# A change to a kernel

A Trainium2 kernel in Tile for eight cores. Each change is traced through the code before it is run; then its result is given, and at the end why.

## The inputs

From the reference program:

~~~python
kernel_name = 'mk_adj_resnorm_d4_adj_256_89f9fb'
~~~

The reference program's inputs, by name, type and shape, before any split over the cores:

~~~text
x: bfloat16 [16, 1024, 256]
adj: bfloat16 [16, 1024, 1024]
L0_gnn_W_q: bfloat16 [256, 256]
L0_gnn_W_k: bfloat16 [256, 256]
L0_gnn_W_v: bfloat16 [256, 256]
L0_gnn_W_e: bfloat16 [8, 1]
L0_gnn_W_o: bfloat16 [256, 256]
L1_gnn_gamma: bfloat16 [256]
L1_gnn_beta: bfloat16 [256]
L1_gnn_W_self: bfloat16 [256, 256]
L1_gnn_W_neigh: bfloat16 [256, 256]
L2_gnn_W_rel: bfloat16 [256, 256]
L2_gnn_b_rel: bfloat16 [256]
L2_gnn_W_root: bfloat16 [256, 256]
L2_gnn_ln_gamma: bfloat16 [256]
L2_gnn_ln_beta: bfloat16 [256]
L3_gnn_eps: bfloat16 [1]
L3_gnn_W1: bfloat16 [256, 512]
L3_gnn_b1: bfloat16 [512]
L3_gnn_W2: bfloat16 [512, 256]
L3_gnn_b2: bfloat16 [256]
~~~

## The kernel

This version passes the check below.

~~~python
from collections import deque
from contextlib import ExitStack
import concourse.bass as bass
from concourse import mybir
from concourse.masks import make_identity
BF = mybir.dt.bfloat16
F32 = mybir.dt.float32
I32 = mybir.dt.int32
ACT = mybir.ActivationFunctionType
ALU = mybir.AluOpType
PSUM = bass.MemoryType.PSUM
BIG = 1e30
EPS = 1e-5
NB, T, D, H, HD = 2, 8, 256, 8, 32
IB = 256
DVE_HEADS = ((3,), (2, 3))
def input_shard_spec():
    ax = ("core_a", "core_b", "hbm")
    return {"x": (ax, None, None), "adj": (ax, None, None)}
def kernel(tc, ins, outs):
    with ExitStack() as es:
        _body(tc, tc.nc, ins, outs, es)
def _body(tc, nc, ins, outs, es):
    nc.scalar.preload_act_table_set("natural_log_exp_and_others")
    const = es.enter_context(tc.tile_pool(name="const", bufs=1))
    sb = es.enter_context(tc.tile_pool(name="sb", bufs=2))
    small = es.enter_context(tc.tile_pool(name="small", bufs=4))
    ps_ = es.enter_context(tc.tile_pool(name="ps", bufs=1, space=PSUM))
    def bank(shape, dt, tag="mm"):
        return ps_.tile(shape, dt, name=tag, tag=tag, bufs={"sc": 5, "mm": 2, "acc": 1}[tag])
    xnat = [const.tile([128, T, D], BF, name=f"x0_{b}") for b in range(NB)]
    nat = {}
    def load_x(b):
        nc.sync.dma_start(out=xnat[b][:], in_=ins["x"][b].rearrange("(p t) f -> p t f", t=T))
    def load_adj(b, c):
        nat[b, c] = sb.tile([128, 2, 1024], BF, name="nat", tag="nat", bufs=3)
        nc.sync.dma_start(out=nat[b, c][:], in_=ins["adj"][b].rearrange("(p t) j -> p t j", t=T)[:, 2 * c : 2 * c + 2, :])
    def load_w(name, kt, cols, eng):
        w = const.tile([128, kt, cols], BF, name="w_" + name)
        eng.dma_start(out=w[:], in_=ins[name].rearrange("(k p) o -> p k o", p=128))
        return w
    load_x(0)
    wk, wq, wv = (load_w("L0_gnn_W_" + c, 2, D, nc.scalar) for c in "kqv")
    load_adj(0, 0)
    we_b = const.tile([128, H], BF, name="we_b")
    nc.gpsimd.dma_start(out=we_b[:], in_=ins["L0_gnn_W_e"].rearrange("h o -> (o h)").partition_broadcast(128))
    ident = const.tile([128, 128], BF, name="ident")
    make_identity(nc, ident[:])
    load_adj(0, 1)
    wo = load_w("L0_gnn_W_o", 2, D, nc.sync)
    load_adj(0, 2)
    load_adj(0, 3)
    ones = const.tile([128, 1], BF, name="ones")
    nc.vector.memset(ones[:], 1.0)
    eps_t = const.tile([128, 1], F32, name="eps_t")
    nc.vector.memset(eps_t[:], EPS)
    vx = [const.tile([128, T, H, HD + 1], BF, name=f"vx{b}") for b in range(NB)]
    for b in range(NB):
        nc.gpsimd.memset(vx[b][:, :, :, HD : HD + 1], 1.0)
    wef = const.tile([128, H], F32, name="wef")
    neg = const.tile([128, H], F32, name="neg")
    sgn = const.tile([128, H], F32, name="sgn")
    negi = const.tile([1, H], I32, name="negi")
    diag = const.tile([128, H, 128], BF, name="diag")
    nc.vector.tensor_copy(out=wef[:], in_=we_b[:])
    nc.vector.tensor_scalar(out=neg[:], in0=wef[:], scalar1=0.0, scalar2=None, op0=ALU.is_lt)
    nc.vector.tensor_copy(out=negi[:], in_=neg[0:1, :])
    nc.vector.tensor_scalar(out=sgn[:], in0=neg[:], scalar1=-2.0, scalar2=1.0, op0=ALU.mult, op1=ALU.add)
    nc.vector.tensor_tensor(out=wef[:], in0=wef[:], in1=sgn[:], op=ALU.mult)
    nc.vector.tensor_scalar(out=wef[:], in0=wef[:], scalar1=1e-20, scalar2=None, op0=ALU.max)
    nc.vector.tensor_tensor(out=wef[:], in0=wef[:], in1=sgn[:], op=ALU.mult)
    wT = {}
    def w_transpose(nm, w, eng):
        ps = bank([128, 2, D], BF, "sc")
        for kt in range(2):
            for ot in range(2):
                nc.tensor.transpose(ps[:, kt, ot * 128 : (ot + 1) * 128], w[:, ot, kt * 128 : (kt + 1) * 128], ident[:])
        wT[nm] = const.tile([128, 2, D], BF, name=f"wT{nm}")
        eng(out=wT[nm][:], in_=ps[:])
    adjT = [const.tile([128, T, 1024], BF, name=f"adjT{b}") for b in range(NB)]
    qT = [const.tile([128, 2, 1024], BF, name=f"qT{b}") for b in range(NB)]
    kT = [const.tile([128, 2, 1024], BF, name=f"kT{b}") for b in range(NB)]
    s_in = [const.tile([128, T], F32, name=f"s_in{b}") for b in range(NB)]
    s_out = [const.tile([128, T], F32, name=f"s_out{b}") for b in range(NB)]
    apn = {}
    xT = [None] * NB
    def cp(e, out, in_):
        (nc.scalar.copy if e == "A" else nc.vector.tensor_copy)(out=out, in_=in_)
    def x_transpose(b, tag, e):
        xT[b] = sb.tile([128, 2, 1024], BF, name="xT", tag="xT", bufs=1)
        for f in range(2):
            ps = bank([128, 1024], BF, tag)
            for t in range(T):
                nc.tensor.transpose(ps[:, t * 128 : (t + 1) * 128], xnat[b][:, t, f * 128 : (f + 1) * 128], ident[:])
            cp(e[f], xT[b][:, f, :], ps[:])
    def proj(b, nm, hg, ih, tag, e):
        dst = (qT if nm == "q" else kT)[b]
        ps = bank([128, 512], F32, tag)
        sl = slice(ih * 512, (ih + 1) * 512)
        for k in range(2):
            nc.tensor.matmul(ps[:], wT[nm][:, k, hg * 128 : (hg + 1) * 128], xT[b][:, k, sl], start=(k == 0), stop=(k == 1))
        if nm == "k":
            cp(e, dst[:, hg, sl], ps[:])
        elif e == "A":
            nc.scalar.mul(out=dst[:, hg, sl], in_=ps[:], mul=HD**-0.5)
        else:
            nc.vector.tensor_scalar(out=dst[:, hg, sl], in0=ps[:], scalar1=HD**-0.5, scalar2=None, op0=ALU.mult)
    def vproj(b, j2, tag, e):
        ps = bank([128, 2, D], F32, tag)
        for u in range(2):
            for k in range(2):
                jt = j2 * 2 + u
                nc.tensor.matmul(ps[:, u, :], xT[b][:, k, jt * 128 : (jt + 1) * 128], wT["v"][:, k, :], start=(k == 0), stop=(k == 1))
        for u in range(2):
            cp(e, vx[b][:, j2 * 2 + u, :, 0:HD], ps[:, u, :].rearrange("p (h d) -> p h d", d=HD))
    def adj_tile(b, c, u, tag, e, pool_an):
        if u == 0:
            apn[b, c] = sb.tile([128, 2, T, IB], BF, name="apn", tag="apn", bufs=2)
        ps = bank([128, T, 128], BF, tag)
        for tj in range(T):
            nc.tensor.transpose(ps[:, tj, :], nat[b, c][:, u, bass.DynSlice(tj, 128, T)], ident[:])
        t = 2 * c + u
        cs = slice(t * 128, (t + 1) * 128)
        us = slice(u * 128, (u + 1) * 128)
        cp(e, adjT[b][:, :, cs], ps[:])
        m = sb.tile([128, T, 128], BF, name="msk", tag="msk", bufs=2)
        nc.vector.tensor_scalar(out=m[:], in0=adjT[b][:, :, cs], scalar1=0.0, scalar2=-BIG, op0=ALU.is_equal, op1=ALU.mult)
        nc.vector.tensor_tensor(out=apn[b, c][:, 0, :, us], in0=adjT[b][:, :, cs], in1=m[:], op=ALU.add)
        (nc.gpsimd if pool_an else nc.vector).tensor_tensor(out=apn[b, c][:, 1, :, us], in0=adjT[b][:, :, cs], in1=m[:], op=ALU.subtract)
    def degrees(b, c):
        ps = bank([128, T + 2], F32, "mm")
        n = 0
        for tj in range(T):
            for u in range(2):
                nc.tensor.matmul(ps[:, tj : tj + 1], nat[b, c][:, u, bass.DynSlice(tj, 128, T)], ones[:], start=(n == 0), stop=False, skip_group_check=True)
                n += 1
        for u in range(2):
            for jt in range(T):
                nc.tensor.matmul(ps[:, T + u : T + u + 1], adjT[b][:, jt, (2 * c + u) * 128 : (2 * c + u + 1) * 128], ones[:], start=False, stop=(n == 31), skip_group_check=True)
                n += 1
        if c == 0:
            nc.vector.tensor_copy(out=s_out[b][:], in_=ps[:, 0:T])
        else:
            nc.vector.tensor_tensor(out=s_out[b][:], in0=ps[:, 0:T], in1=s_out[b][:], op=ALU.add)
        inv_sqrt(s_in[b][:, 2 * c : 2 * c + 2], ps[:, T : T + 2], 1.0, 2)
    def inv_sqrt(dst, src, sg, n):
        z = small.tile([128, n], F32, name="z", tag=f"z{n}")
        nc.vector.tensor_scalar(out=z[:], in0=src, scalar1=0.0, scalar2=None, op0=ALU.is_equal)
        nc.vector.tensor_tensor(out=dst, in0=src, in1=z[:], op=ALU.add)
        nc.scalar.activation(out=dst, in_=dst, func=ACT.Ln)
        nc.scalar.activation(out=dst, in_=dst, func=ACT.Exp, scale=-0.5)
        nc.vector.tensor_scalar(out=z[:], in0=z[:], scalar1=-sg, scalar2=sg, op0=ALU.mult, op1=ALU.add)
        nc.vector.tensor_tensor(out=dst, in0=dst, in1=z[:], op=ALU.mult)
    att = {}
    rs = [const.tile([128, 4, 2, 2, 4], F32, name=f"rs{b}") for b in range(NB)]
    def attention(b):
        pend = deque()
        def av(n):
            while len(pend) > n:
                ib, hg, jp, r, p, acc = pend.popleft()
                for u in range(2):
                    for it in range(2):
                        first = jp == 0 and u == 0 and r == 0 and it == 0
                        last = jp == 3 and u == 1 and r == 3 and it == 1
                        if first:
                            acc.append(bank([128, 2, 4, HD + 1], F32, "acc"))
                        nc.tensor.matmul(acc[0][:, it, r, :], p[:, u, it * 128 : (it + 1) * 128], vx[b][:, jp * 2 + u, hg * 4 + r, :],
                                         start=first, stop=last, skip_group_check=True)
                if jp == 3 and r == 3:
                    w = rs[b][:, ib, hg, :, :]
                    nc.vector.reciprocal(out=w, in_=acc[0][:, :, :, HD])
                    nc.vector.tensor_tensor(out=att[b, ib][:, :, hg * 128 : (hg + 1) * 128].rearrange("p t (h d) -> p t h d", d=HD),
                                            in0=acc[0][:, :, :, 0:HD], in1=w.unsqueeze(3).to_broadcast([128, 2, 4, HD]), op=ALU.mult)
        for ib in range(4):
            isl = slice(ib * IB, (ib + 1) * IB)
            att[b, ib] = sb.tile([128, 2, D], BF, name="att", tag="att", bufs=3)
            for hg in range(2):
                acc = []
                for jp in range(4):
                    j0 = jp * 2
                    lag = len(pend)
                    sc = [None] * 4
                    def bias(r, sel):
                        return apn[b, ib][:, bass.ds(sel[hg * 4 + r], 1), j0 : j0 + 2, :].rearrange("p o j i -> p (o j) i")
                    for r in range(4):
                        sc[r] = bank([128, 2, IB], F32, "sc")
                        if r not in DVE_HEADS[b]:
                            nc.tensor.matmul(sc[r][:], diag[:, hg * 4 + r, :], bias(r, sel_pe), start=True, stop=False, skip_group_check=True)
                        if r < 3:
                            lag -= 1
                            av(max(lag, 2))
                    for u in range(2):
                        for r in range(4):
                            nc.tensor.matmul(sc[r][:, u, :], kT[b][32 * r : 32 * r + 32, hg, (j0 + u) * 128 : (j0 + u + 1) * 128],
                                             qT[b][32 * r : 32 * r + 32, hg, isl], start=(u == 0 and r in DVE_HEADS[b]), stop=(u == 1),
                                             tile_position=(32 * r, 0), skip_group_check=True)
                    av(2)
                    for r in range(4):
                        h = hg * 4 + r
                        if r in DVE_HEADS[b]:
                            nc.vector.scalar_tensor_tensor(out=sc[r][:], in0=bias(r, sel_dve), scalar=wef[:, h : h + 1], in1=sc[r][:], op0=ALU.mult, op1=ALU.add)
                    for r in range(4):
                        p = sb.tile([128, 2, IB], BF, name="P", tag="P", bufs=8)
                        nc.scalar.activation(out=p[:], in_=sc[r][:], func=ACT.Exp)
                        pend.append((ib, hg, jp, r, p, acc))
                    yield
        av(0)
        yield
    def ln(y, xo, xh=None, act=True):
        st = small.tile([128, 2, 6], F32, name="st", tag="st")
        mv = small.tile([128, 2, 2], F32, name="mv", tag="mv")
        rstd = small.tile([128, 2], F32, name="rstd", tag="rstd")
        nmr = small.tile([128, 2], F32, name="nmr", tag="nmr")
        for u in range(2):
            nc.vector.bn_stats(out=st[:, u, :], in_=y[:, u, :])
            nc.vector.bn_aggr(out=mv[:, u, :], in_=st[:, u, :])
        nc.scalar.activation(out=rstd[:], in_=mv[:, :, 1], func=ACT.Ln, bias=eps_t[:])
        nc.scalar.activation(out=rstd[:], in_=rstd[:], func=ACT.Exp, scale=-0.5)
        nc.vector.scalar_tensor_tensor(out=nmr[:], in0=mv[:, :, 0], scalar=-1.0, in1=rstd[:], op0=ALU.mult, op1=ALU.mult)
        for u in range(2):
            if act:
                nc.scalar.activation(out=xo[:, u, :], in_=y[:, u, :], func=ACT.Identity, scale=rstd[:, u : u + 1], bias=nmr[:, u : u + 1])
            else:
                nc.vector.tensor_scalar(out=xo[:, u, :], in0=y[:, u, :], scalar1=rstd[:, u : u + 1], scalar2=nmr[:, u : u + 1], op0=ALU.mult, op1=ALU.add)
        if xh is not None:
            r2 = small.tile([128, 2], F32, name="r2", tag="r2")
            nc.vector.tensor_tensor(out=r2[:], in0=rstd[:], in1=rstd[:], op=ALU.mult)
            nc.vector.tensor_tensor(out=r2[:], in0=r2[:], in1=mv[:, :, 1], op=ALU.mult)
            nc.scalar.activation(out=r2[:], in_=r2[:], func=ACT.Ln, bias=eps_t[:])
            nc.scalar.activation(out=r2[:], in_=r2[:], func=ACT.Exp, scale=-0.5)
            for u in range(2):
                nc.vector.tensor_scalar(out=xh[:, u, :], in0=xo[:, u, :], scalar1=r2[:, u : u + 1], scalar2=None, op0=ALU.mult)
    class Lazy(dict):
        def __init__(self, tag, shape, bufs):
            self.tag, self.shape, self.bufs = tag, shape, bufs
        def __missing__(self, b):
            self[b] = sb.tile(self.shape, BF, name=self.tag, tag=self.tag, bufs=self.bufs)
            return self[b]
    x1 = x2 = x3 = xo4 = Lazy("xs", [128, T, D], 2)
    hT = [Lazy("hT", [128, 2, 1024], 2)] * 2
    us = [Lazy("us", [128, T, D], 3) for _ in range(2)]
    W = {}
    def tsl(c):
        return slice(2 * c, 2 * c + 2)
    def to_T(b, l, c, src, g, be):
        ps = bank([128, 2, 256], BF)
        for f in range(2):
            for u in range(2):
                nc.tensor.transpose(ps[:, f, u * 128 : (u + 1) * 128], src[:, u, f * 128 : (f + 1) * 128], ident[:])
        for f in range(2):
            nc.vector.tensor_scalar(out=hT[l][b][:, f, c * 256 : (c + 1) * 256], in0=ps[:, f, :], scalar1=g[:, f : f + 1], scalar2=be[:, f : f + 1], op0=ALU.mult, op1=ALU.add)
    def post(b, c):
        ps = bank([128, 2, 256], BF)
        for f in range(2):
            for u in range(2):
                nc.tensor.transpose(ps[:, f, u * 128 : (u + 1) * 128], att[b, c][:, u, f * 128 : (f + 1) * 128], ident[:])
        aT = sb.tile([128, 2, 256], BF, name="aT", tag="aT")
        nc.vector.tensor_copy(out=aT[:], in_=ps[:])
        yield
        ps = bank([128, 2, D], F32)
        for u in range(2):
            for k in range(2):
                nc.tensor.matmul(ps[:, u, :], aT[:, k, u * 128 : (u + 1) * 128], wT["o"][:, k, :], start=(k == 0), stop=(k == 1))
        y = sb.tile([128, 2, D], F32, name="y", tag="y", bufs=2)
        nc.vector.tensor_tensor(out=y[:], in0=ps[:], in1=xnat[b][:, tsl(c), :], op=ALU.add)
        xh = sb.tile([128, 2, D], BF, name="xh", tag="xh", bufs=3)
        ln(y, x1[b][:, tsl(c), :], xh)
        yield
        to_T(b, 0, c, xh, W["g1"], W["be1"])
        yield
        ps = bank([128, 2, D], F32)
        for u in range(2):
            for k in range(2):
                t = 2 * c + u
                nc.tensor.matmul(ps[:, u, :], hT[0][b][:, k, t * 128 : (t + 1) * 128], W["wn"][:, k, :], start=(k == 0), stop=(k == 1))
        for u in range(2):
            t = 2 * c + u
            nc.vector.tensor_scalar(out=us[0][b][:, t, :], in0=ps[:, u, :], scalar1=s_in[b][:, t : t + 1], scalar2=None, op0=ALU.mult)
        yield
    def layer1(b):
        inv_sqrt(s_out[b][:], s_out[b][:], -1.0, T)
        for c in range(4):
            w = sb.tile([128, 2, D], F32, name="w", tag="w", bufs=2)
            ps = bank([128, 2, D], F32)
            for u in range(2):
                t = 2 * c + u
                for k in range(2):
                    nc.tensor.matmul(ps[:, u, :], hT[0][b][:, k, t * 128 : (t + 1) * 128], W["wsum"][:, k, :], start=(k == 0), stop=(k == 1))
            nc.scalar.copy(out=w[:], in_=ps[:])
            yield
            ps = bank([128, 2, D], F32)
            for u in range(2):
                t = 2 * c + u
                for jt in range(T):
                    nc.tensor.matmul(ps[:, u, :], adjT[b][:, jt, t * 128 : (t + 1) * 128], us[0][b][:, jt, :], start=(jt == 0), stop=(jt == T - 1))
                yield
            for u in range(2):
                t = 2 * c + u
                nc.vector.scalar_tensor_tensor(out=w[:, u, :], in0=ps[:, u, :], scalar=s_out[b][:, t : t + 1], in1=w[:, u, :], op0=ALU.mult, op1=ALU.add)
            a = sb.tile([128, 2, D], F32, name="a", tag="a", bufs=2)
            nc.scalar.activation(out=a[:], in_=w[:], func=ACT.Abs)
            nc.scalar.activation(out=a[:], in_=a[:], func=ACT.Exp, scale=-1.0)
            nc.scalar.activation(out=a[:], in_=a[:], func=ACT.Ln, bias=1.0)
            nc.vector.scalar_tensor_tensor(out=w[:], in0=w[:], scalar=0.0, in1=x1[b][:, tsl(c), :], op0=ALU.max, op1=ALU.add)
            y = sb.tile([128, 2, D], F32, name="y", tag="y", bufs=2)
            nc.vector.tensor_tensor(out=y[:], in0=w[:], in1=a[:], op=ALU.add)
            xh = sb.tile([128, 2, D], BF, name="xh", tag="xh", bufs=3)
            ln(y, x2[b][:, tsl(c), :], xh)
            yield
            to_T(b, 1, c, xh, W["g2"], W["be2"])
            yield
            ps = bank([128, 2, D], F32)
            for u in range(2):
                t = 2 * c + u
                for k in range(2):
                    nc.tensor.matmul(ps[:, u, :], hT[1][b][:, k, t * 128 : (t + 1) * 128], W["wrel"][:, k, :], start=(k == 0), stop=(k == 1))
            nc.scalar.copy(out=us[1][b][:, tsl(c), :], in_=ps[:])
            yield
    def layer2(b):
        for c in range(4):
            xx = sb.tile([128, 2, D], BF, name="xx", tag="xx", bufs=2)
            nc.gpsimd.tensor_tensor(out=xx[:], in0=x2[b][:, tsl(c), :], in1=x2[b][:, tsl(c), :], op=ALU.add)
            ps = bank([128, 2, D], F32)
            for u in range(2):
                t = 2 * c + u
                nc.tensor.matmul(ps[:, u, :], one_row[:], W["brel"][:], start=True, stop=False)
                for k in range(2):
                    nc.tensor.matmul(ps[:, u, :], hT[1][b][:, k, t * 128 : (t + 1) * 128], W["wroot"][:, k, :], start=False, stop=False)
                for jt in range(T):
                    nc.tensor.matmul(ps[:, u, :], adjT[b][:, jt, t * 128 : (t + 1) * 128], us[1][b][:, jt, :], start=False, stop=(jt == T - 1))
                yield
            y = sb.tile([128, 2, D], F32, name="y", tag="y", bufs=2)
            nc.vector.scalar_tensor_tensor(out=y[:], in0=ps[:], scalar=0.0, in1=xx[:], op0=ALU.max, op1=ALU.add)
            ln(y, x3[b][:, tsl(c), :])
            yield
    def layer3(b):
        h3 = sb.tile([128, 2, 1024], BF, name="h3", tag="xT", bufs=1)
        hid = {}
        def agg(ih, f):
            ps = bank([128, 512], F32)
            for jt in range(T):
                nc.tensor.matmul(ps[:], x3[b][:, jt, f * 128 : (f + 1) * 128], adjT[b][:, jt, ih * 512 : (ih + 1) * 512], start=(jt == 0), stop=False)
            for u in range(4):
                nc.tensor.matmul(ps[:, u * 128 : (u + 1) * 128], x3[b][:, ih * 4 + u, f * 128 : (f + 1) * 128], W["eident"][:], start=False, stop=(u == 3))
            cp("AD"[f], h3[:, f, ih * 512 : (ih + 1) * 512], ps[:])
        def hidden(ih, m):
            if m == 0:
                hid[ih] = sb.tile([128, 4, 512], BF, name="hid", tag="hid", bufs=1)
            isl = slice(ih * 512, (ih + 1) * 512)
            ps = bank([128, 512], F32)
            for k in range(2):
                nc.tensor.matmul(ps[:], W["w1"][:, k, m * 128 : (m + 1) * 128], h3[:, k, isl], start=(k == 0), stop=(k == 1))
            if m % 2 == 0:
                nc.scalar.activation(out=hid[ih][:, m, :], in_=ps[:], func=ACT.Relu, bias=W["b1"][:, m : m + 1])
            else:
                nc.vector.tensor_scalar(out=hid[ih][:, m, :], in0=ps[:], scalar1=W["b1"][:, m : m + 1], scalar2=0.0, op0=ALU.add, op1=ALU.max)
        def final(c):
            xb = sb.tile([128, 2, D], F32, name="xb", tag="xb", bufs=2)
            nc.gpsimd.tensor_tensor(out=xb[:], in0=x3[b][:, tsl(c), :], in1=W["b2"][:].unsqueeze(1).to_broadcast([128, 2, D]), op=ALU.add)
            ps = bank([128, 2, D], F32)
            for u in range(2):
                t = 2 * c + u
                for m in range(4):
                    nc.tensor.matmul(ps[:, u, :], hid[c // 2][:, m, (t % 4) * 128 : (t % 4 + 1) * 128], W["w2"][:, m, :], start=(m == 0), stop=(m == 3))
            y = sb.tile([128, 2, D], F32, name="y", tag="y", bufs=2)
            nc.vector.tensor_tensor(out=y[:], in0=ps[:], in1=xb[:], op=ALU.add)
            ln(y, xo4[b][:, tsl(c), :])
        for args in ((0, 0), (0, 1), (1, 0)):
            agg(*args)
            yield
        for m in range(4):
            hidden(0, m)
            yield
        agg(1, 1)
        yield
        for c in range(2):
            final(c)
            yield
        gather(b, 0)
        for m in range(4):
            hidden(1, m)
            yield
        for c in range(2, 4):
            final(c)
            yield
        gather(b, 1)
        yield
    dst = outs[0].rearrange("(r b) (p t) f -> b p r (t f)", b=NB, t=T)
    def gather(b, hf):
        ev = sb.tile([128, 8, 4 * D], BF, name="ev", tag="ev", bufs=1)
        with tc.collective(replica_groups=[list(range(8))], shared_outs=[ev[:]], sems=1) as cc:
            (recv,) = cc.sems
            n = cc.remote_dma_broadcast_einops(ev[:], xo4[b][:, hf * 4 : hf * 4 + 4, :].rearrange("p t f -> p (t f)"), remote_sem=recv, repeat="R p f -> S p R f")
            cc.wait_inc(recv, n, acquire=[ev[:]])
        for q in range(2):
            nc.sync.dma_start(out=dst[b][:, 4 * q : 4 * q + 4, hf * 4 * D : (hf + 1) * 4 * D], in_=ev[:, 4 * q : 4 * q + 4, :])
    x_transpose(0, "sc", "AD")
    w_transpose("k", wk, nc.scalar.copy)
    w_transpose("q", wq, nc.vector.tensor_copy)
    for hg in range(2):
        proj(0, "q", hg, 0, "sc", "D")
        for ih in range(2):
            proj(0, "k", hg, ih, "sc", "A")
    w_transpose("v", wv, nc.scalar.copy)
    for j2 in range(4):
        vproj(0, j2, "sc", "A")
    for u in range(2):
        adj_tile(0, 0, u, "sc", "A", False)
    for h in range(H):
        nc.vector.tensor_scalar(out=diag[:, h, :], in0=ident[:], scalar1=wef[:, h : h + 1], scalar2=None, op0=ALU.mult)
    sel_pe = [nc.tensor.value_load(negi[0:1, h : h + 1], min_val=0, max_val=1) for h in range(H)]
    dve_h = set(DVE_HEADS[0]) | set(DVE_HEADS[1])
    sel_dve = {h: nc.vector.value_load(negi[0:1, h : h + 1], min_val=0, max_val=1) for h in range(H) if h % 4 in dve_h}
    for hg in range(2):
        proj(0, "q", hg, 1, "sc", "D")
    w_transpose("o", wo, nc.vector.tensor_copy)
    one_row = const.tile([128, 128], BF, name="one_row")
    def load_rest():
        load_x(1)
        W["wn"], W["ws"] = load_w("L1_gnn_W_neigh", 2, D, nc.gpsimd), load_w("L1_gnn_W_self", 2, D, nc.gpsimd)
        def load_vec(name, kt):
            v = const.tile([128, kt], BF, name="v_" + name)
            nc.gpsimd.dma_start(out=v[:], in_=ins[name].rearrange("(k p) -> p k", p=128))
            vf = const.tile([128, kt], F32, name="vf_" + name)
            nc.gpsimd.tensor_copy(out=vf[:], in_=v[:])
            return vf
        W["g1"], W["be1"] = load_vec("L1_gnn_gamma", 2), load_vec("L1_gnn_beta", 2)
        W["wsum"] = const.tile([128, 2, D], BF, name="wsum")
        nc.gpsimd.tensor_tensor(out=W["wsum"][:], in0=W["ws"][:], in1=W["wn"][:], op=ALU.add)
        W["wrel"], W["wroot"] = load_w("L2_gnn_W_rel", 2, D, nc.gpsimd), load_w("L2_gnn_W_root", 2, D, nc.gpsimd)
        W["w1"], W["w2"] = load_w("L3_gnn_W1", 2, 512, nc.gpsimd), load_w("L3_gnn_W2", 4, D, nc.gpsimd)
        W["g2"], W["be2"] = load_vec("L2_gnn_ln_gamma", 2), load_vec("L2_gnn_ln_beta", 2)
        W["b1"] = load_vec("L3_gnn_b1", 4)
        W["b2"] = const.tile([128, D], BF, name="b2")
        nc.gpsimd.dma_start(out=W["b2"][:], in_=ins["L3_gnn_b2"][:].partition_broadcast(128))
        W["brel"] = const.tile([128, D], BF, name="brel")
        nc.gpsimd.memset(W["brel"][:], 0.0)
        nc.gpsimd.dma_start(out=W["brel"][0:1, :], in_=ins["L2_gnn_b_rel"][:].unsqueeze(0))
        nc.gpsimd.memset(one_row[:], 0.0)
        nc.gpsimd.memset(one_row[0:1, :], 1.0)
        epsb = const.tile([128, 1], BF, name="epsb")
        nc.gpsimd.dma_start(out=epsb[:], in_=ins["L3_gnn_eps"][:].partition_broadcast(128))
        eps1 = const.tile([128, 1], F32, name="eps1")
        nc.gpsimd.tensor_scalar(out=eps1[:], in0=epsb[:], scalar1=1.0, scalar2=None, op0=ALU.add)
        W["eident"] = const.tile([128, 128], BF, name="eident")
        nc.gpsimd.tensor_scalar(out=W["eident"][:], in0=ident[:], scalar1=eps1[:], scalar2=None, op0=ALU.mult)
    def call(fn, *a):
        fn(*a)
        yield
    def seq(*gens):
        for g in gens:
            yield from g
    def prep_chunk(b, c):
        for u in range(2):
            yield from call(adj_tile, b, c, u, "mm", "D", True)
        yield from call(degrees, b, c)
        if b == 0:
            load_adj(1, c)
    def prep_x1():
        yield from call(x_transpose, 1, "mm", "DD")
        for nm in "kq":
            for hg in range(2):
                for ih in range(2):
                    yield from call(proj, 1, nm, hg, ih, "mm", "D")
        for j2 in range(4):
            yield from call(vproj, 1, j2, "mm", "D")
    queue = deque()
    def background(n):
        while n > 0 and queue:
            try:
                next(queue[0])
                n -= 1
            except StopIteration:
                queue.popleft()
    def run(att_gen, steps, per):
        acc = 0.0
        for _ in range(steps):
            next(att_gen, None)
            acc += per
            background(int(acc))
            acc -= int(acc)
    load_rest()
    a0, a1 = attention(0), attention(1)
    queue.extend([call(degrees, 0, 0), call(load_adj, 1, 0), prep_chunk(0, 1)])
    run(a0, 8, 0.8)
    background(100)
    queue.extend([prep_chunk(0, 2), prep_x1()])
    run(a0, 2, 1.25)
    queue.appendleft(post(0, 0))
    run(a0, 6, 1.25)
    queue.appendleft(prep_chunk(0, 3))
    run(a0, 2, 2.0)
    queue.appendleft(post(0, 1))
    queue.append(prep_chunk(1, 0))
    run(a0, 8, 2.0)
    queue.appendleft(post(0, 2))
    run(a0, 7, 2.0)
    background(100)
    queue.extend([post(0, 3), prep_chunk(1, 1), layer1(0)])
    run(a1, 8, 2.2)
    queue.appendleft(prep_chunk(1, 2))
    run(a1, 2, 2.2)
    queue.appendleft(post(1, 0))
    queue.extend([layer2(0), layer3(0)])
    run(a1, 6, 2.2)
    queue.appendleft(prep_chunk(1, 3))
    run(a1, 2, 2.2)
    queue.appendleft(post(1, 1))
    run(a1, 8, 2.2)
    queue.appendleft(post(1, 2))
    run(a1, 7, 2.2)
    for _ in seq(post(1, 3), layer1(1), layer2(1), layer3(1)):
        background(1)
    background(1000)
~~~

## The check

Each version is built for the chip and then run in the instruction-level simulator with its race detector on. The run must end, and the outputs must be finite and agree with the reference within bounds. A version can fail by a data race, a semaphore race, a deadlock, NaN or inf, wrong values, a read of memory that it has not written, or a refusal by the build. The simulator fills memory that was never written with NaN and refuses most reads of bytes that still belong to an earlier tile. Tile gives a tile its slot at its first write; tiles of one tag take their slots in the order in which the code first writes them, while other ready work may be reordered; a deadlock over slots is found when the kernel is built.

## Change 1, to the kernel above

~~~diff
--- before.py
+++ after.py
@@ -13,7 +13,7 @@
 EPS = 1e-5
 NB, T, D, H, HD = 2, 8, 256, 8, 32
 IB = 256
-DVE_HEADS = ((3,), (2, 3))
+DVE_HEADS = ((), (3,))
 def input_shard_spec():
     ax = ("core_a", "core_b", "hbm")
     return {"x": (ax, None, None), "adj": (ax, None, None)}
@@ -35,43 +35,55 @@
     def load_adj(b, c):
         nat[b, c] = sb.tile([128, 2, 1024], BF, name="nat", tag="nat", bufs=3)
         nc.sync.dma_start(out=nat[b, c][:], in_=ins["adj"][b].rearrange("(p t) j -> p t j", t=T)[:, 2 * c : 2 * c + 2, :])
-    def load_w(name, kt, cols, eng):
-        w = const.tile([128, kt, cols], BF, name="w_" + name)
+    def load_w(name, kt, cols, eng, temp=False):
+        w = sb.tile([128, kt, cols], BF, name="P", tag="P", bufs=8) if temp else const.tile([128, kt, cols], BF, name="w_" + name)
         eng.dma_start(out=w[:], in_=ins[name].rearrange("(k p) o -> p k o", p=128))
         return w
     load_x(0)
-    wk, wq, wv = (load_w("L0_gnn_W_" + c, 2, D, nc.scalar) for c in "kqv")
+    we_b = const.tile([128, H], BF, name="we_b")
+    nc.scalar.dma_start(out=we_b[:], in_=ins["L0_gnn_W_e"].rearrange("h o -> (o h)").partition_broadcast(128))
+    wk, wq = (load_w("L0_gnn_W_" + c, 2, D, nc.scalar, True) for c in "kq")
     load_adj(0, 0)
-    we_b = const.tile([128, H], BF, name="we_b")
-    nc.gpsimd.dma_start(out=we_b[:], in_=ins["L0_gnn_W_e"].rearrange("h o -> (o h)").partition_broadcast(128))
+    wv = load_w("L0_gnn_W_v", 2, D, nc.scalar, True)
+    load_adj(0, 1)
+    wo = load_w("L0_gnn_W_o", 2, D, nc.sync, True)
+    load_adj(0, 2)
+    warm = sb.tile([128, 512], BF, name="P", tag="P", bufs=8)
+    nc.gpsimd.memset(warm[:], 0.0)
     ident = const.tile([128, 128], BF, name="ident")
     make_identity(nc, ident[:])
-    load_adj(0, 1)
-    wo = load_w("L0_gnn_W_o", 2, D, nc.sync)
-    load_adj(0, 2)
-    load_adj(0, 3)
-    ones = const.tile([128, 1], BF, name="ones")
-    nc.vector.memset(ones[:], 1.0)
+    pow2 = const.tile([128, H], F32, name="pow2")
+    for h in range(H):
+        nc.gpsimd.memset(pow2[:, h : h + 1], float(1 << h))
     eps_t = const.tile([128, 1], F32, name="eps_t")
-    nc.vector.memset(eps_t[:], EPS)
+    nc.gpsimd.memset(eps_t[:], EPS)
     vx = [const.tile([128, T, H, HD + 1], BF, name=f"vx{b}") for b in range(NB)]
     for b in range(NB):
         nc.gpsimd.memset(vx[b][:, :, :, HD : HD + 1], 1.0)
     wef = const.tile([128, H], F32, name="wef")
     neg = const.tile([128, H], F32, name="neg")
     sgn = const.tile([128, H], F32, name="sgn")
-    negi = const.tile([1, H], I32, name="negi")
+    mask = const.tile([128, 1], F32, name="mask")
+    maski = const.tile([128, 1], I32, name="maski")
     diag = const.tile([128, H, 128], BF, name="diag")
-    nc.vector.tensor_copy(out=wef[:], in_=we_b[:])
-    nc.vector.tensor_scalar(out=neg[:], in0=wef[:], scalar1=0.0, scalar2=None, op0=ALU.is_lt)
-    nc.vector.tensor_copy(out=negi[:], in_=neg[0:1, :])
-    nc.vector.tensor_scalar(out=sgn[:], in0=neg[:], scalar1=-2.0, scalar2=1.0, op0=ALU.mult, op1=ALU.add)
-    nc.vector.tensor_tensor(out=wef[:], in0=wef[:], in1=sgn[:], op=ALU.mult)
-    nc.vector.tensor_scalar(out=wef[:], in0=wef[:], scalar1=1e-20, scalar2=None, op0=ALU.max)
-    nc.vector.tensor_tensor(out=wef[:], in0=wef[:], in1=sgn[:], op=ALU.mult)
+    def edge_weights():
+        nc.vector.tensor_copy(out=wef[:], in_=we_b[:])
+        nc.vector.tensor_scalar(out=neg[:], in0=wef[:], scalar1=0.0, scalar2=None, op0=ALU.is_lt)
+        nc.vector.tensor_scalar(out=sgn[:], in0=neg[:], scalar1=-2.0, scalar2=1.0, op0=ALU.mult, op1=ALU.add)
+        nc.vector.tensor_tensor(out=neg[:], in0=neg[:], in1=pow2[:], op=ALU.mult)
+        nc.vector.reduce_sum(out=mask[:], in_=neg[:], axis=mybir.AxisListType.X)
+        nc.vector.tensor_copy(out=maski[:], in_=mask[:])
+        nc.vector.tensor_tensor(out=wef[:], in0=wef[:], in1=sgn[:], op=ALU.mult)
+        nc.vector.tensor_scalar(out=wef[:], in0=wef[:], scalar1=1e-20, scalar2=None, op0=ALU.max)
+        nc.vector.tensor_tensor(out=wef[:], in0=wef[:], in1=sgn[:], op=ALU.mult)
+        for h in range(H):
+            nc.vector.tensor_scalar(out=diag[:, h, :], in0=ident[:], scalar1=wef[:, h : h + 1], scalar2=None, op0=ALU.mult)
+    def signs(eng, heads):
+        v = eng.value_load(maski[0:1, 0:1], min_val=0, max_val=255)
+        return {h: eng.snap((v >> h) & 1, min_val=0, max_val=1) for h in heads}
     wT = {}
-    def w_transpose(nm, w, eng):
-        ps = bank([128, 2, D], BF, "sc")
+    def w_transpose(nm, w, eng, tag="sc"):
+        ps = bank([128, 2, D], BF, tag)
         for kt in range(2):
             for ot in range(2):
                 nc.tensor.transpose(ps[:, kt, ot * 128 : (ot + 1) * 128], w[:, ot, kt * 128 : (kt + 1) * 128], ident[:])
@@ -83,6 +95,8 @@
     s_in = [const.tile([128, T], F32, name=f"s_in{b}") for b in range(NB)]
     s_out = [const.tile([128, T], F32, name=f"s_out{b}") for b in range(NB)]
     apn = {}
+    for b in range(NB):
+        nc.gpsimd.memset(s_out[b][:], 0.0)
     xT = [None] * NB
     def cp(e, out, in_):
         (nc.scalar.copy if e == "A" else nc.vector.tensor_copy)(out=out, in_=in_)
@@ -111,38 +125,38 @@
             for k in range(2):
                 jt = j2 * 2 + u
                 nc.tensor.matmul(ps[:, u, :], xT[b][:, k, jt * 128 : (jt + 1) * 128], wT["v"][:, k, :], start=(k == 0), stop=(k == 1))
-        for u in range(2):
-            cp(e, vx[b][:, j2 * 2 + u, :, 0:HD], ps[:, u, :].rearrange("p (h d) -> p h d", d=HD))
-    def adj_tile(b, c, u, tag, e, pool_an):
-        if u == 0:
-            apn[b, c] = sb.tile([128, 2, T, IB], BF, name="apn", tag="apn", bufs=2)
+        cp(e, vx[b][:, j2 * 2 : j2 * 2 + 2, :, 0:HD], ps[:].rearrange("p u (h d) -> p u h d", d=HD))
+    def adj_T(b, c, u, tag, e):
         ps = bank([128, T, 128], BF, tag)
         for tj in range(T):
             nc.tensor.transpose(ps[:, tj, :], nat[b, c][:, u, bass.DynSlice(tj, 128, T)], ident[:])
         t = 2 * c + u
-        cs = slice(t * 128, (t + 1) * 128)
+        cp(e, adjT[b][:, :, t * 128 : (t + 1) * 128], ps[:])
+    def adj_mask(b, c, u, pool_an):
+        if u == 0:
+            apn[b, c] = sb.tile([128, 2, T, IB], BF, name="apn", tag="apn", bufs=2)
+        src = adjT[b][:, :, (2 * c + u) * 128 : (2 * c + u + 1) * 128]
         us = slice(u * 128, (u + 1) * 128)
-        cp(e, adjT[b][:, :, cs], ps[:])
         m = sb.tile([128, T, 128], BF, name="msk", tag="msk", bufs=2)
-        nc.vector.tensor_scalar(out=m[:], in0=adjT[b][:, :, cs], scalar1=0.0, scalar2=-BIG, op0=ALU.is_equal, op1=ALU.mult)
-        nc.vector.tensor_tensor(out=apn[b, c][:, 0, :, us], in0=adjT[b][:, :, cs], in1=m[:], op=ALU.add)
-        (nc.gpsimd if pool_an else nc.vector).tensor_tensor(out=apn[b, c][:, 1, :, us], in0=adjT[b][:, :, cs], in1=m[:], op=ALU.subtract)
+        nc.vector.tensor_scalar(out=m[:], in0=src, scalar1=0.0, scalar2=-BIG, op0=ALU.is_equal, op1=ALU.mult)
+        nc.vector.tensor_tensor(out=apn[b, c][:, 0, :, us], in0=src, in1=m[:], op=ALU.add)
+        (nc.gpsimd if pool_an else nc.vector).tensor_tensor(out=apn[b, c][:, 1, :, us], in0=src, in1=m[:], op=ALU.subtract)
+    def pool_sum(dst, src, n, length):
+        t = sb.tile([128, 1024], F32, name="tree", tag="tree", bufs=1)
+        v = t[:, 0 : n * length // 2].rearrange("p (n l) -> p n l", n=n)
+        half = length // 2
+        nc.gpsimd.tensor_tensor(out=v, in0=src[:, :, 0:half], in1=src[:, :, half:length], op=ALU.add)
+        while half > 2:
+            half //= 2
+            nc.gpsimd.tensor_tensor(out=v[:, :, 0:half], in0=v[:, :, 0:half], in1=v[:, :, half : 2 * half], op=ALU.add)
+        nc.gpsimd.tensor_tensor(out=dst, in0=v[:, :, 0], in1=v[:, :, 1], op=ALU.add)
     def degrees(b, c):
-        ps = bank([128, T + 2], F32, "mm")
-        n = 0
-        for tj in range(T):
-            for u in range(2):
-                nc.tensor.matmul(ps[:, tj : tj + 1], nat[b, c][:, u, bass.DynSlice(tj, 128, T)], ones[:], start=(n == 0), stop=False, skip_group_check=True)
-                n += 1
-        for u in range(2):
-            for jt in range(T):
-                nc.tensor.matmul(ps[:, T + u : T + u + 1], adjT[b][:, jt, (2 * c + u) * 128 : (2 * c + u + 1) * 128], ones[:], start=False, stop=(n == 31), skip_group_check=True)
-                n += 1
-        if c == 0:
-            nc.vector.tensor_copy(out=s_out[b][:], in_=ps[:, 0:T])
-        else:
-            nc.vector.tensor_tensor(out=s_out[b][:], in0=ps[:, 0:T], in1=s_out[b][:], op=ALU.add)
-        inv_sqrt(s_in[b][:, 2 * c : 2 * c + 2], ps[:, T : T + 2], 1.0, 2)
+        z2 = small.tile([128, 2], F32, name="dg2", tag="dg2")
+        pool_sum(z2[:], nat[b, c][:], 2, 1024)
+        inv_sqrt(s_in[b][:, 2 * c : 2 * c + 2], z2[:], 1.0, 2)
+        z = small.tile([128, T], F32, name="dg", tag="dg")
+        pool_sum(z[:], adjT[b][:, :, c * 256 : (c + 1) * 256], T, 256)
+        nc.gpsimd.tensor_tensor(out=s_out[b][:], in0=z[:], in1=s_out[b][:], op=ALU.add)
     def inv_sqrt(dst, src, sg, n):
         z = small.tile([128, n], F32, name="z", tag=f"z{n}")
         nc.vector.tensor_scalar(out=z[:], in0=src, scalar1=0.0, scalar2=None, op0=ALU.is_equal)
@@ -206,7 +220,7 @@
                     yield
         av(0)
         yield
-    def ln(y, xo, xh=None, act=True):
+    def ln(y, xo, xh=None, act=False):
         st = small.tile([128, 2, 6], F32, name="st", tag="st")
         mv = small.tile([128, 2, 2], F32, name="mv", tag="mv")
         rstd = small.tile([128, 2], F32, name="rstd", tag="rstd")
@@ -394,26 +408,36 @@
             cc.wait_inc(recv, n, acquire=[ev[:]])
         for q in range(2):
             nc.sync.dma_start(out=dst[b][:, 4 * q : 4 * q + 4, hf * 4 * D : (hf + 1) * 4 * D], in_=ev[:, 4 * q : 4 * q + 4, :])
-    x_transpose(0, "sc", "AD")
-    w_transpose("k", wk, nc.scalar.copy)
-    w_transpose("q", wq, nc.vector.tensor_copy)
-    for hg in range(2):
-        proj(0, "q", hg, 0, "sc", "D")
-        for ih in range(2):
-            proj(0, "k", hg, ih, "sc", "A")
-    w_transpose("v", wv, nc.scalar.copy)
-    for j2 in range(4):
-        vproj(0, j2, "sc", "A")
-    for u in range(2):
-        adj_tile(0, 0, u, "sc", "A", False)
-    for h in range(H):
-        nc.vector.tensor_scalar(out=diag[:, h, :], in0=ident[:], scalar1=wef[:, h : h + 1], scalar2=None, op0=ALU.mult)
-    sel_pe = [nc.tensor.value_load(negi[0:1, h : h + 1], min_val=0, max_val=1) for h in range(H)]
+    with tc.manual_schedule(engines={mybir.EngineType.PE, mybir.EngineType.Activation, mybir.EngineType.DVE}):
+        for _ in range(11):
+            ps = bank([128, 512], F32, "mm")
+            nc.tensor.matmul(ps[:], warm[:, 0:128], warm[:], start=True, stop=True)
+        edge_weights()
+        x_transpose(0, "sc", "DA")
+        w_transpose("k", wk, nc.scalar.copy)
+        w_transpose("q", wq, nc.vector.tensor_copy)
+        proj(0, "k", 0, 0, "sc", "A")
+        proj(0, "q", 0, 0, "sc", "D")
+        adj_T(0, 0, 0, "sc", "A")
+        adj_mask(0, 0, 0, False)
+        adj_T(0, 0, 1, "sc", "A")
+        adj_mask(0, 0, 1, False)
+        proj(0, "k", 0, 1, "sc", "A")
+        w_transpose("v", wv, nc.scalar.copy)
+        sel_pe = signs(nc.tensor, range(H))
+        vproj(0, 0, "mm", "A")
+        vproj(0, 1, "mm", "A")
+        proj(0, "q", 1, 0, "mm", "D")
+        proj(0, "k", 1, 0, "mm", "A")
+        vproj(0, 2, "mm", "A")
+        vproj(0, 3, "mm", "D")
+        proj(0, "k", 1, 1, "mm", "D")
+        w_transpose("o", wo, nc.scalar.copy, "mm")
     dve_h = set(DVE_HEADS[0]) | set(DVE_HEADS[1])
-    sel_dve = {h: nc.vector.value_load(negi[0:1, h : h + 1], min_val=0, max_val=1) for h in range(H) if h % 4 in dve_h}
-    for hg in range(2):
-        proj(0, "q", hg, 1, "sc", "D")
-    w_transpose("o", wo, nc.vector.tensor_copy)
+    sel_dve = signs(nc.vector, [h for h in range(H) if h % 4 in dve_h])
+    def rest0():
+        yield from call(proj, 0, "q", 0, 1, "mm", "D")
+        yield from call(proj, 0, "q", 1, 1, "mm", "D")
     one_row = const.tile([128, 128], BF, name="one_row")
     def load_rest():
         load_x(1)
@@ -452,7 +476,8 @@
             yield from g
     def prep_chunk(b, c):
         for u in range(2):
-            yield from call(adj_tile, b, c, u, "mm", "D", True)
+            yield from call(adj_T, b, c, u, "mm", "D")
+            adj_mask(b, c, u, True)
         yield from call(degrees, b, c)
         if b == 0:
             load_adj(1, c)
@@ -481,8 +506,8 @@
             acc -= int(acc)
     load_rest()
     a0, a1 = attention(0), attention(1)
-    queue.extend([call(degrees, 0, 0), call(load_adj, 1, 0), prep_chunk(0, 1)])
-    run(a0, 8, 0.8)
+    queue.extend([call(load_adj, 0, 3), prep_chunk(0, 1), rest0(), call(degrees, 0, 0), call(load_adj, 1, 0)])
+    run(a0, 8, 1.1)
     background(100)
     queue.extend([prep_chunk(0, 2), prep_x1()])
     run(a0, 2, 1.25)
~~~

### Trace

1. The diff by hunk, as facts only.
- `DVE_HEADS` becomes `((), (3,))`. This moves the bias of some heads from DVE to PE, in `sc` banks.
- `load_w(temp=True)` puts wk, wq, wv and wo in tag `P` (8 slots of 1024 B). `warm` is a fifth `P` tile. `we_b` moves to the scalar queue. `load_adj(0, 3)` leaves the prologue.
- `ones` and `negi` go. `pow2`, `mask` and `maski` come. `edge_weights` and `signs` replace the direct code.
- `s_out` is zeroed on gpsimd. `vproj` makes one copy. `adj_tile` splits into `adj_T` and `adj_mask`.
- `degrees` uses gpsimd trees in tag `tree` (1 slot, 4096 B).
- `ln` defaults to DVE. The prologue sits in `tc.manual_schedule`. `rest0` and a new first queue appear.

2. Heads. For b=0 every r runs the diag matmul with `start=True` over all 512 columns. The kT matmuls then have `start=False`, so they add onto set bits. For b=1, r=3, u=0 has `start=True` and clears the bank. u=1 has `start=False` on clear bits and overwrites, as the Trainium skill's PSUM page states for the flags. DVE then adds the bias. `sel_pe` covers 0..7, and `sel_dve` covers h=3 and 7, the only ones used. For b=0 the first write of sc[3] now comes before the QK matmuls and needs the bank of the preceding step's sc[2], whose `Exp` needs only a P slot.

3. P slots. Five early tiles take 5 of 8. Their last readers are the four `w_transpose` calls and the 11 warm matmuls, all traced before attention. In attention, `av(2)` leaves 2 and four are appended, making 6 live. The next step pops to 5, 4, 3, then 2. Six never exceeds 8, so no `Exp` waits on a later matmul.

4. Sign mask. `neg` is 0 or 1. `sgn` is computed from it first, and only afterwards does `neg[:] * pow2[:]` overwrite it, so the order is right. The sum is at most 255, exact in fp32, and `maski` takes it as int32. Bit h is `(v >> h) & 1`, the old negi[h]. `pow2` is filled column by column for h=0..7 before the read. Whether the expression type has `>>` and `&`, and whether `snap` takes bounds, is not printed. PE holds about nine registers against eight before.

5. Names read in the block. `diag` needs `ident` (made earlier) and `wef`. `warm` is memset on gpsimd. `wT["k"]` and `wT["q"]` precede their `proj`, and `wT["v"]` precedes the first `vproj`. K is produced for (hg,ih) = (0,0), (0,1), (1,0), (1,1), and V for j2=0..3. Q is produced for ih=0 on both hg. Who writes q for columns 512..1023 before ib=2 at step 17? `rest0` does, and `background(100)` after step 8 empties the queue. No name reads `ones`, `negi` or `adj_tile` any more.

6. Manual order. Could fixed order on PE, ACT and DVE close a cycle? Code order is itself a valid serial order here. Each ACT or DVE copy reads a bank filled earlier in code, and each reused `mm` or `sc` slot has its last reader earlier. The warm banks have no readers and alternate over 2 slots. External inputs come from sync, scalar DMAs and gpsimd traced before. `apn[0, 0]` takes one of two free slots.

7. `nat` slots (3), the riskiest place. Before attention, (0,0), (0,1) and (0,2) fill all three. The queue then traces `load_adj(0,3)` while `degrees(0,0)`, a reader of nat(0,0), is traced later, after `prep_chunk(0,1)`. Is this a cycle? (0,3) needs (0,0) or (0,1) freed. `degrees(0,1)` needs adjT columns from nat(0,1) and the free `tree` slot. `degrees(0,0)` needs nat(0,0), adjT from the block and `tree` after `degrees(0,1)`. Neither needs (0,3), nor any sync transfer queued behind it, so both run on gpsimd and release their slots.

8. The following loads come in the order (0,3), (1,1), (1,0), (1,2), (1,3). In fixed rotation (1,1) takes slot 1 after chunk (0,1). (1,0) takes slot 2 after chunk (0,2). (1,2) takes slot 0 after chunk (0,3), and (1,3) takes slot 1 after chunk (1,1). Chunk (0,2) does not wait on (1,0), chunk (0,3) needs only slot 0, and chunk (1,1) only slot 1. The swapped order of (1,1) and (1,0) therefore makes no loop.

9. Chunk pacing. The first eight steps give 8 background units and then a full drain, so `apn[0,1]` exists at step 9. For chunk (0,2), 2 units trace both `adj_T` calls and mask u=0. Then 7 units cover post(0,0) (4) and the resume that traces mask u=1, before step 17. Chunk (0,3) gets its 3 units in the two steps after 16. `xT` has one slot, and its last batch-0 readers in `rest0` precede `prep_x1`.

10. Degrees. For n=2, length 1024: v is 2×512, then halves 256 down to 2, then columns 0 and 1. For n=8, length 256: v is 8×128, the same 1024 floats. In-place adds write in0's own positions and read a disjoint upper half. The row sum of nat gives s_in. The sum of adjT over the chunk's 256 columns gives the column sum of j = tj + 8·jj, matching the old ps[:, tj]. `s_out` starts at 0 by memset, and layer1 reads it after all four chunks. All operands are in SBUF, so the Trainium skill's PSUM ban on GpSimd is kept.

11. Operands. The merged `vproj` copy is [128,2,8,32] on both sides, in one 2 KiB bank, with bf16 output in SBUF. `ln` on DVE takes two [128,1] fp32 scalars of one dtype. The `we_b` DMA does not cast, so HWDGE may issue it.

12. Space. Four const weights of 1024 B go (4096) and `tree` adds 4096. Large tiles total 83456 (const) + 120832 (sb) + 4096 (tree) = 208384 B. Small tiles at 32 B rounding add about 2048, giving about 210432 of about 212,800 B. The growth over the passing version is about 288 B, and about 2,400 B remain. PSUM stays at 5+2+1 banks.

13. Weighing. No certain fault was met. The riskiest new access is the fourth `nat` load, closed by `pool_sum(z2[:], nat[b, c][:], 2, 1024)` needing nothing from that load. What remains is unseen builder behaviour around `manual_schedule` and the snapped shift expressions. The forecast is that the version passes.

Verdict before the run: it passes the check (chance of passing: 85 in 100).

### Result

The version passed the check.

## Why change 1 passed

A near version read memory that it had not written, or went out of bounds:

~~~text
concourse.bass_interp.WorkerFailure: Worker process crashed during simulation: 1 (exit code 1), 2 (exit code 1), 3 (exit code 1), 4 (exit code 1), 5 (exit code 1), 6 (exit code 1), 7 (exit code 1), 8 (exit code 1)
Worker 1 raised RuntimeError: Attempt to read data for sbuf tensor s_out0_162 (id: 36) accessed memory that's uninitialized
(The other workers' errors are in this exception's `raised`, and on stderr.)
~~~

From that version to this one:

~~~diff
--- before.py
+++ after.py
@@ -96,4 +96,6 @@
     s_out = [const.tile([128, T], F32, name=f"s_out{b}") for b in range(NB)]
     apn = {}
+    for b in range(NB):
+        nc.gpsimd.memset(s_out[b][:], 0.0)
     xT = [None] * NB
     def cp(e, out, in_):
@@ -154,7 +156,6 @@
         inv_sqrt(s_in[b][:, 2 * c : 2 * c + 2], z2[:], 1.0, 2)
         z = small.tile([128, T], F32, name="dg", tag="dg")
-        pool_sum((s_out[b] if c == 0 else z)[:], adjT[b][:, :, c * 256 : (c + 1) * 256], T, 256)
-        if c:
-            nc.gpsimd.tensor_tensor(out=s_out[b][:], in0=z[:], in1=s_out[b][:], op=ALU.add)
+        pool_sum(z[:], adjT[b][:, :, c * 256 : (c + 1) * 256], T, 256)
+        nc.gpsimd.tensor_tensor(out=s_out[b][:], in0=z[:], in1=s_out[b][:], op=ALU.add)
     def inv_sqrt(dst, src, sg, n):
         z = small.tile([128, n], F32, name="z", tag=f"z{n}")
~~~

The easiest place to break is the running sum in `s_out[0]`. The new queue places `prep_chunk(0, 1)` before `call(degrees, 0, 0)`, so the sum for c=1 is traced ahead of the one for c=0. The near version stored only at c=0 (`s_out[b] if c == 0 else z`) and added for other c. Its c=1 add therefore read `s_out[0]` before any write. The message says just that: `s_out0_162` "accessed memory that's uninitialized". The instruction is not named, but in that version the c=1 add is the first access to `s_out[0]` in code order, and the first store to it comes only with c=0. Had the read gone through, the later c=0 store would also have erased chunk 1's share (not run).

The passing version runs `nc.gpsimd.memset(s_out[b][:], 0.0)` ahead of every call of `degrees` and adds for every c, so the four chunks may come in any order. Tile tracks the memset, the adds and the reads in `inv_sqrt` as dependencies on one tile. The rule is the simulator's, from the check's text: a version can fail by a read of memory that it has not written.

The earlier kernel also stored at c=0 and added later. It was protected by its queue, which put `call(degrees, 0, 0)` before `prep_chunk(0, 1)`. Batch 1 keeps that order, since `prep_chunk(1, 0)` is queued before `prep_chunk(1, 1)`.

On a chip. No chip run of this version is shown, and a pass in the simulator leaves that open.

The trace in hindsight. The forecast was right. Step 10 decided it, with "`s_out` starts at 0 by memset". Step 7 had already noted that `degrees(0,0)` is traced after `degrees(0,1)`, but the trace never joined the two facts and step 13 named the `nat` load as the riskiest access instead. The space sum of step 12 recounts to 83456 + 120832 + 4096 = 208384 B.

The result settles the doubts left to unseen builder behaviour: in step 4, that `(v >> h) & 1` and the bounded `snap` build; in steps 6 and 13, that the `manual_schedule` block closes no cycle. Step 8 rested on an assumed fixed rotation of slots; the pass shows that no slot deadlock was found, not which slots were given.

To carry over. When a change reorders the calls that accumulate into a buffer, check whether one particular call does the first store; if it may now come later, put that call first again, or give the buffer a zero fill before all of them and an add in every call.
